# A change to a kernel

A Trainium2 kernel in raw Bass. Each change is traced through the code before it is run; then its result is given, and at the end why.

## The reference

~~~python
import numpy as np
import jax
import jax.numpy as jnp
def _softmax(x, axis=-1):
    return jax.nn.softmax(x, axis=axis)
def _gelu(x):
    return jax.nn.gelu(x, approximate=True)
def _silu(x):
    return jax.nn.silu(x)
def _sigmoid(x):
    return jax.nn.sigmoid(x)
def _layernorm(x, axis=-1, eps=1e-05):
    m = jnp.mean(x, axis=axis, keepdims=True)
    v = jnp.var(x, axis=axis, keepdims=True)
    return (x - m) / jnp.sqrt(v + eps)
def _scatter_add(tgt, idx, src, axis=0):
    return tgt.at[idx].add(src)
def _segment_sum(src, seg, n):
    return jax.ops.segment_sum(src, seg, n)
kernel_name = 'mk_rec_standalone_d1_rec_r8_6164b9'
def setup_inputs(seed: int=0):
    np.random.seed(seed)
    _w = jnp.asarray
    def _rec_inputs():
        import jax
        import jax.numpy as jnp
        _rk = jax.random.key(seed)
        r_x = -7.10856e-05 + 0.999911 * jax.random.normal(jax.random.fold_in(_rk, 1), (2048, 64, 128), jnp.float32)
        return r_x
    r_x = _rec_inputs()
    def _L0_rec_setup():
        import jax, jax.numpy as jnp
        import numpy as np
        B, M, D, DP = (1024, 64, 128, 128)
        key = jax.random.key(seed)
        kx, kq, kk, kv, kr = jax.random.split(key, 5)
        scale = 1.0 / np.sqrt(D)
        return {'x': jax.random.normal(kx, (B, M, D), dtype=jnp.float32), 'Wq': jax.random.normal(kq, (D, DP), dtype=jnp.float32) * scale, 'Wk': jax.random.normal(kk, (D, DP), dtype=jnp.float32) * scale, 'Wv': jax.random.normal(kv, (D, DP), dtype=jnp.float32) * scale, 'Wr': jax.random.normal(kr, (D, DP), dtype=jnp.float32) * scale}
    _L0_rec_all = _L0_rec_setup()
    _L0_rec_in = {k: v for k, v in _L0_rec_all.items() if k in ('Wq', 'Wk', 'Wv', 'Wr')}
    del _L0_rec_all
    return {'r_x': r_x, 'L0_rec_Wq': _L0_rec_in['Wq'], 'L0_rec_Wk': _L0_rec_in['Wk'], 'L0_rec_Wv': _L0_rec_in['Wv'], 'L0_rec_Wr': _L0_rec_in['Wr']}
def reference(r_x, L0_rec_Wq, L0_rec_Wk, L0_rec_Wv, L0_rec_Wr):
    import jax
    import jax.numpy as jnp
    def _L0_rec_ref(x, Wq, Wk, Wv, Wr):
        import jax, jax.numpy as jnp
        import numpy as np
        B, M, D, DP = (1024, 64, 128, 128)
        q = jnp.einsum('bmd,de->bme', x, Wq)
        k = jnp.einsum('bmd,de->bme', x, Wk)
        v = jnp.einsum('bmd,de->bme', x, Wv)
        r = jnp.einsum('bmd,de->bme', x, Wr)
        scores = jnp.einsum('bme,bne->bmn', q, k)
        alphas = jax.nn.softmax(scores, axis=2)
        new_e = jnp.einsum('bmn,bne->bme', alphas, v)
        return jax.nn.relu(r + new_e)
    y = _L0_rec_ref(r_x, L0_rec_Wq, L0_rec_Wk, L0_rec_Wv, L0_rec_Wr)
    return y
_drawn_inputs = setup_inputs
def setup_inputs(seed=0):
    import zlib
    import numpy as np
    out = dict(_drawn_inputs(seed))
    spreads = {}
    factors = {}
    for name, (base, spread) in spreads.items():
        noise = np.random.default_rng([zlib.crc32(name.encode()), seed]).standard_normal(out[name].shape)
        drawn = base * np.exp(spread * noise) if base else spread * noise
        out[name] = jnp.asarray(drawn.astype(out[name].dtype))
    for name, factor in factors.items():
        out[name] = (out[name] * factor).astype(out[name].dtype)
    return out
~~~

## The kernel

This version passes the check below.

~~~python
from contextlib import ExitStack
import concourse.bass as bass
from concourse import mybir
def recommender_self_attention(
    nc: bass.Bass,
    x: bass.AP,
    Wq: bass.AP,
    Wk: bass.AP,
    Wv: bass.AP,
    Wr: bass.AP,
    out: bass.AP,
):
    fp32 = mybir.dt.float32
    fp32r = mybir.dt.float32r
    ALU = mybir.AluOpType
    ACT = mybir.ActivationFunctionType
    AX = mybir.AxisListType
    B, M, D = x.shape
    P = 128
    T = 2
    PAIRS = B * M // (P * T)
    C = 2
    SLOTS = 3
    U = C * SLOTS
    SC, RC, VC, PC = 0, P, 2 * P, 3 * P
    W3 = 3 * P
    ROUND_A = 2
    ROUND_Z = (PAIRS - 2) // U
    x_chunks = x.flatten_outer_dims().rearrange("(c t p) d -> c p t d", p=P, t=C * T)
    out_chunks = out.flatten_outer_dims().rearrange("(c t p) d -> c p t d", p=P, t=C * T)
    with ExitStack() as ctx:
        def sb(name, shape, dtype=fp32):
            return ctx.enter_context(nc.sbuf_tensor(name, shape, dtype))
        def sem(name):
            return ctx.enter_context(nc.semaphore(name))
        w_in = sb("w_in", [P, 4, D])
        w_t = sb("w_t", [P, 2, D])
        ident = sb("ident", [P, P])
        g_hi = sb("g_hi", [P, D], fp32r)
        g_lo = sb("g_lo", [P, D], fp32r)
        x_in = sb("x_in", [P, SLOTS, C * T, D])
        xt_hi = sb("xt_hi", [P, 3, T * P], fp32r)
        xt_lo = sb("xt_lo", [P, 3, T * P], fp32r)
        mv_hi = sb("mv_hi", [P, 2, T, W3], fp32r)
        mv_lo = sb("mv_lo", [P, 2, T, W3], fp32r)
        scores = sb("scores", [P, 2, T, M])
        shifted = sb("shifted", [P, 2, T, M])
        probs = sb("probs", [P, 2, T, M])
        row_max = sb("row_max", [P, 2, T, 1])
        row_sum = sb("row_sum", [P, 2, T, 1])
        row_inv = sb("row_inv", [P, 2, T, 1])
        p_norm = sb("p_norm", [P, 2, T, M])
        diag_t = sb("diag_t", [P, 2, T, P])
        v_sb = sb("v_sb", [P, 3, T, D])
        y_out = sb("y_out", [P, SLOTS, C * T, D])
        xt_ps = ctx.enter_context(nc.psum_tensor("xt_ps", [P, 512], fp32))
        t_ps = ctx.enter_context(nc.psum_tensor("t_ps", [P, 512], fp32))
        prod = ctx.enter_context(nc.psum_tensor("prod", [P, 3, T, 512], fp32))
        weights_loaded = sem("weights_loaded")
        ident_ready = sem("ident_ready")
        zeros_ready = sem("zeros_ready")
        w_t_ready = sem("w_t_ready")
        w_t_copied = sem("w_t_copied")
        g_ready = sem("g_ready")
        g_hi_ready = sem("g_hi_ready")
        w_hi_ready = sem("w_hi_ready")
        split_ready = sem("split_ready")
        x_loaded = [sem(f"x_loaded_{s}") for s in range(SLOTS)]
        y_stored = [sem(f"y_stored_{s}") for s in range(SLOTS)]
        xt_ready = sem("xt_ready")
        xt_hi_ready = sem("xt_hi_ready")
        xt_lo_ready = sem("xt_lo_ready")
        t_ready = sem("t_ready")
        t_hi_ready = sem("t_hi_ready")
        t_lo_ready = sem("t_lo_ready")
        prod_ready = sem("prod_ready")
        scores_copied = sem("scores_copied")
        v_copied = sem("v_copied")
        max_ready = sem("max_ready")
        shift_ready = sem("shift_ready")
        exp_ready = sem("exp_ready")
        sum_ready = sem("sum_ready")
        inv_ready = sem("inv_ready")
        p_ready = sem("p_ready")
        pt_ready = sem("pt_ready")
        pt0_copied = sem("pt0_copied")
        pt1_copied = sem("pt1_copied")
        y_ready = sem("y_ready")
        y0_copied = sem("y0_copied")
        y1_copied = sem("y1_copied")
        block = ctx.enter_context(nc.Block())
        def exists(j):
            return not isinstance(j, int) or 0 <= j < PAIRS
        def past(j, n):
            return not isinstance(j, int) or j >= n
        def run(engine, step, first, end):
            for i in range(first, ROUND_A * U):
                step(i, i // U, i % U)
            with engine.Fori(ROUND_A, ROUND_Z) as k:
                i = engine.snap(k * U)
                for r in range(U):
                    step(i + r, k, r)
            for i in range(ROUND_Z * U, end):
                step(i, i // U, i % U)
        @block.sync
        def _(sp):
            for n, w in enumerate((Wq, Wk, Wr, Wv)):
                sp.dma_start(w_in[:, n, :], w).then_inc(weights_loaded, 16)
            def load(c, s):
                sp.dma_start(x_in[:, s], x_chunks[c]).then_inc(x_loaded[s], 16)
            def store(c, s):
                sp.wait_ge(y0_copied, (c + 1) * C)
                sp.wait_ge(y1_copied, (c + 1) * C)
                sp.dma_start(out_chunks[c], y_out[:, s]).then_inc(y_stored[s], 16)
            def reload(c, s):
                sp.wait_ge(xt_ready, (c + 1 - SLOTS) * C)
                load(c, s)
            chunks = PAIRS // C
            for c in range(SLOTS):
                load(c, c)
            for c in range(SLOTS, 2 * SLOTS):
                reload(c, c - SLOTS)
            loop_end = chunks // SLOTS * SLOTS
            with sp.Fori(2, chunks // SLOTS) as k:
                for s in range(SLOTS):
                    store((k - 2) * SLOTS + s, s)
                    reload(k * SLOTS + s, s)
            for c in range(loop_end, chunks):
                reload(c, c % SLOTS)
            for c in range(loop_end - 2 * SLOTS, chunks):
                store(c, c % SLOTS)
            for s in range(SLOTS):
                sp.wait_ge(y_stored[s], 16 * len(range(s, chunks, SLOTS)))
        @block.tensor
        def _(pe):
            pe.wait_ge(weights_loaded, 64)
            pe.wait_ge(ident_ready, 1)
            for n in range(2):
                last = pe.transpose(xt_ps[:, n * P:(n + 1) * P], w_in[:, n, :], ident[:])
            last.then_inc(w_t_ready, 1)
            pe.wait_ge(w_t_copied, 1)
            pe.matmul(t_ps[:, 0:D], w_t[:, 1, :], w_t[:, 0, :], start=True, stop=True).then_inc(g_ready, 1)
            pe.wait_ge(split_ready, 2)
            def transpose_x(j, k, r):
                if r % C == 0:
                    pe.wait_ge(x_loaded[r // C], k * 16 + 16)
                if past(j, 1):
                    pe.wait_ge(xt_lo_ready, j)
                for t in range(T):
                    last = pe.transpose(xt_ps[:, t * P:(t + 1) * P], x_in[:, r // C, r % C * T + t, :], ident[:])
                last.then_inc(xt_ready, 1)
            def project_t(j, r):
                pe.wait_ge(xt_hi_ready, j + 1)
                pe.wait_ge(xt_lo_ready, j + 1)
                if past(j, 1):
                    pe.wait_ge(t_lo_ready, j)
                o = t_ps[:, 0:T * P]
                pe.matmul(o, g_hi[:], xt_hi[:, r % 3], start=True, stop=False)
                pe.matmul(o, g_lo[:], xt_hi[:, r % 3], start=False, stop=False)
                pe.matmul(o, g_hi[:], xt_lo[:, r % 3], start=False, stop=True).then_inc(t_ready, 1)
            def transpose_p(j, r):
                pe.wait_ge(p_ready, j + 1)
                pe.wait_ge(v_copied, j + 1)
                pe.matmul(prod[:, r % 3, 0, PC:PC + P], p_norm[:, r % 2].rearrange("p a b -> p (a b)"), ident[:],
                          is_transpose=True, start=False, stop=True, skip_group_check=True).then_inc(pt_ready, 1)
            def product(j, r):
                pe.wait_ge(t_hi_ready, j + 1)
                pe.wait_ge(t_lo_ready, j + 1)
                for t in range(T):
                    if past(j, 3):
                        pe.wait_ge((y0_copied, y1_copied)[t], j - 2)
                    o = prod[:, r % 3, t, 0:W3]
                    xh = xt_hi[:, r % 3, t * P:(t + 1) * P]
                    xl = xt_lo[:, r % 3, t * P:(t + 1) * P]
                    pe.matmul(o, xh, mv_hi[:, r % 2, t], start=True, stop=False, skip_group_check=True)
                    pe.matmul(o, xh, mv_lo[:, r % 2, t], start=False, stop=False, skip_group_check=True)
                    last = pe.matmul(o, xl, mv_hi[:, r % 2, t], start=False, stop=False, skip_group_check=True)
                    last.then_inc(prod_ready, 1)
            def attend(j, r):
                pe.wait_ge(pt0_copied, j + 1)
                pe.wait_ge(pt1_copied, j + 1)
                for t in range(T):
                    pe.matmul(prod[:, r % 3, t, RC:RC + D], diag_t[:, r % 2, t], v_sb[:, r % 3, t],
                              start=False, stop=True, skip_group_check=True).then_inc(y_ready, 1)
            def step(i, k, r):
                if exists(i + 2):
                    transpose_x(i + 2, k + (r + 2) // U, (r + 2) % U)
                if exists(i + 1):
                    project_t(i + 1, (r + 1) % U)
                if exists(i - 2):
                    transpose_p(i - 2, (r - 2) % U)
                if exists(i):
                    product(i, r)
                if exists(i - 2):
                    attend(i - 2, (r - 2) % U)
            run(pe, step, -2, PAIRS + 2)
        @block.scalar
        def _(act):
            act.wait_ge(zeros_ready, 2)
            act.wait_ge(weights_loaded, 64)
            for s in range(2):
                for t in range(T):
                    last = act.copy(mv_hi[:, s, t, RC:W3], w_in[:, 2:4, :].rearrange("p a b -> p (a b)"))
            last.then_inc(w_hi_ready, 1)
            act.wait_ge(w_t_ready, 1)
            act.copy(w_t[:].rearrange("p a b -> p (a b)"), xt_ps[:, 0:2 * P]).then_inc(w_t_copied, 1)
            act.wait_ge(g_ready, 1)
            act.copy(g_hi[:], t_ps[:, 0:D]).then_inc(g_hi_ready, 1)
            def copy_scores(j, r):
                if past(j, 2):
                    act.wait_ge(shift_ready, j - 1)
                for t in range(T):
                    act.wait_ge(prod_ready, j * T + t + 1)
                    for b in range(2):
                        rows = slice(b * M, (b + 1) * M)
                        act.copy(scores[t * M:(t + 1) * M, r % 2, b], prod[rows, r % 3, t, rows])\
                           .then_inc(scores_copied, 1)
            def copy_v(j, r):
                if past(j, 3):
                    act.wait_ge(y_ready, (j - 2) * T)
                act.copy(v_sb[:, r % 3], prod[:, r % 3, :, VC:VC + D]).then_inc(v_copied, 1)
            def round_xt(j, r):
                act.wait_ge(xt_ready, j + 1)
                if past(j, 3):
                    act.wait_ge(prod_ready, (j - 2) * T)
                act.copy(xt_hi[:, r % 3], xt_ps[:, 0:T * P]).then_inc(xt_hi_ready, 1)
            def round_t(j, r):
                act.wait_ge(t_ready, j + 1)
                if past(j, 2):
                    act.wait_ge(prod_ready, (j - 1) * T)
                act.copy(mv_hi[:, r % 2, :, SC:SC + P],
                         t_ps[:, 0:T * P].rearrange("p (t c) -> p t c", t=T)).then_inc(t_hi_ready, 1)
            def exponentials(j, r):
                act.wait_ge(shift_ready, j + 1)
                if past(j, 2):
                    act.wait_ge(p_ready, j - 1)
                act.activation(probs[:, r % 2], shifted[:, r % 2], ACT.Exp).then_inc(exp_ready, 1)
            def copy_pt(j, r):
                act.wait_ge(pt_ready, j + 1)
                if past(j, 2):
                    act.wait_ge(y_ready, (j - 1) * T)
                rows = slice(0, M)
                act.copy(diag_t[rows, r % 2, :, rows],
                         prod[rows, r % 3, 0, PC:PC + P].rearrange("p (t m) -> p t m", t=T)).then_inc(pt0_copied, 1)
            def finish(j, k, r):
                act.wait_ge(y_ready, j * T + 1)
                if r % C == 0 and past(j, U):
                    act.wait_ge(y_stored[r // C], k * 16)
                act.activation(y_out[:, r // C, r % C * T], prod[:, r % 3, 0, RC:RC + D],
                               ACT.Relu).then_inc(y0_copied, 1)
            def step(i, k, r):
                if exists(i - 1):
                    copy_scores(i - 1, (r - 1) % U)
                if exists(i - 3):
                    finish(i - 3, k + (r - 3) // U, (r - 3) % U)
                if exists(i + 2):
                    round_xt(i + 2, (r + 2) % U)
                if exists(i - 1):
                    exponentials(i - 1, (r - 1) % U)
                if exists(i + 1):
                    round_t(i + 1, (r + 1) % U)
                if exists(i - 2):
                    copy_pt(i - 2, (r - 2) % U)
                if exists(i - 1):
                    copy_v(i - 1, (r - 1) % U)
            run(act, step, -2, PAIRS + 3)
        @block.vector
        def _(dve):
            dve.wait_ge(zeros_ready, 2)
            dve.wait_ge(w_hi_ready, 1)
            for s in range(2):
                for t in range(T):
                    last = dve.tensor_tensor(mv_lo[:, s, t, RC:W3], w_in[:, 2:4, :].rearrange("p a b -> p (a b)"),
                                             mv_hi[:, s, t, RC:W3], ALU.subtract)
            last.then_inc(split_ready, 1)
            dve.wait_ge(g_hi_ready, 1)
            dve.tensor_tensor(g_lo[:], t_ps[:, 0:D], g_hi[:], ALU.subtract).then_inc(split_ready, 1)
            def maximum(j, r):
                dve.wait_ge(scores_copied, j * 4 + 4)
                dve.tensor_reduce(row_max[:, r % 2], scores[:, r % 2], AX.X, ALU.max).then_inc(max_ready, 1)
            def shift(j, r):
                dve.wait_ge(max_ready, j + 1)
                dve.tensor_tensor(shifted[:, r % 2], scores[:, r % 2],
                                  row_max[:, r % 2].broadcast_to([P, T, M]), ALU.subtract).then_inc(shift_ready, 1)
            def rest_of_xt(j, r):
                dve.wait_ge(xt_hi_ready, j + 1)
                dve.tensor_tensor(xt_lo[:, r % 3], xt_ps[:, 0:T * P], xt_hi[:, r % 3],
                                  ALU.subtract).then_inc(xt_lo_ready, 1)
            def rest_of_t(j, r):
                dve.wait_ge(t_hi_ready, j + 1)
                dve.tensor_tensor(mv_lo[:, r % 2, :, SC:SC + P], t_ps[:, 0:T * P].rearrange("p (t c) -> p t c", t=T),
                                  mv_hi[:, r % 2, :, SC:SC + P], ALU.subtract).then_inc(t_lo_ready, 1)
            def sums(j, r):
                dve.wait_ge(exp_ready, j + 1)
                dve.tensor_reduce(row_sum[:, r % 2], probs[:, r % 2], AX.X, ALU.add).then_inc(sum_ready, 1)
            def inverses(j, r):
                dve.wait_ge(sum_ready, j + 1)
                dve.reciprocal(row_inv[:, r % 2], row_sum[:, r % 2]).then_inc(inv_ready, 1)
            def finish(j, k, r):
                dve.wait_ge(y_ready, j * T + 2)
                if r % C == 0 and past(j, U):
                    dve.wait_ge(y_stored[r // C], k * 16)
                dve.tensor_scalar(y_out[:, r // C, r % C * T + 1], prod[:, r % 3, 1, RC:RC + D],
                                  0.0, None, ALU.max).then_inc(y1_copied, 1)
            def copy_pt(j, r):
                dve.wait_ge(pt_ready, j + 1)
                if past(j, 2):
                    dve.wait_ge(y_ready, (j - 1) * T)
                rows = slice(M, 2 * M)
                dve.tensor_copy(diag_t[rows, r % 2, :, rows],
                                prod[rows, r % 3, 0, PC:PC + P].rearrange("p (t m) -> p t m", t=T))\
                   .then_inc(pt1_copied, 1)
            def step(i, k, r):
                if exists(i - 1):
                    maximum(i - 1, (r - 1) % U)
                    shift(i - 1, (r - 1) % U)
                if exists(i - 3):
                    finish(i - 3, k + (r - 3) // U, (r - 3) % U)
                if exists(i - 2):
                    copy_pt(i - 2, (r - 2) % U)
                if exists(i - 1):
                    sums(i - 1, (r - 1) % U)
                if exists(i + 2):
                    rest_of_xt(i + 2, (r + 2) % U)
                if exists(i - 1):
                    inverses(i - 1, (r - 1) % U)
                if exists(i + 1):
                    rest_of_t(i + 1, (r + 1) % U)
            run(dve, step, -2, PAIRS + 3)
        @block.gpsimd
        def _(pool):
            pool.memset(ident[:], 0.0).then_inc(zeros_ready, 1)
            pool.memset(diag_t[:], 0.0).then_inc(zeros_ready, 1)
            pool.wait_ge(zeros_ready, 2)
            pool.affine_select(out=ident[:], in_=ident[:], compare_op=ALU.not_equal, fill=1.0, base=0,
                               pattern=[[-1, P]], channel_multiplier=1).then_inc(ident_ready, 1)
            def normalise(j, r):
                pool.wait_ge(inv_ready, j + 1)
                if past(j, 2):
                    pool.wait_ge(pt_ready, j - 1)
                pool.tensor_tensor(p_norm[:, r % 2], probs[:, r % 2],
                                   row_inv[:, r % 2].broadcast_to([P, T, M]), ALU.mult).then_inc(p_ready, 1)
            def step(i, k, r):
                if exists(i):
                    normalise(i, r)
            run(pool, step, 0, PAIRS)
_INS = ['r_x', 'L0_rec_Wq', 'L0_rec_Wk', 'L0_rec_Wv', 'L0_rec_Wr']
def kernel(**inputs):
    import numpy as _np
    import concourse.bacc as _bacc
    from concourse import mybir as _mybir
    from concourse.bass_utils import run_bass_kernel_spmd as _run
    nc = _bacc.Bacc("TRN2", target_bir_lowering=False, num_devices=1)
    arrays, args = {}, []
    for name in _INS:
        a = _np.ascontiguousarray(inputs[name])
        arrays[f"in_{name}_dram"] = a
        args.append(nc.dram_tensor(f"in_{name}_dram", a.shape, _mybir.dt.from_np(a.dtype), kind="ExternalInput").ap())
    x = arrays["in_r_x_dram"]
    args.append(nc.dram_tensor("out_0_dram", x.shape, _mybir.dt.from_np(x.dtype), kind="ExternalOutput").ap())
    recommender_self_attention(nc, *args)
    r = _run(nc, [arrays], core_ids=[0])
    return r.results[0]["out_0_dram"]
~~~

## The check

Each version is built for the chip and then run in the instruction-level simulator with its race detector on. The run must end, and the outputs must be finite and agree with the reference within bounds. A version can fail by a data race, a semaphore race, a deadlock, NaN or inf, wrong values, a read of memory that it has not written, or a refusal by the build. The simulator fills memory that was never written with NaN and refuses most reads of bytes that still belong to an earlier tile.

## Change 1, to the kernel above

~~~diff
--- before.py
+++ after.py
@@ -19,7 +19,7 @@
     P = 128
     T = 2
     PAIRS = B * M // (P * T)
-    C = 2
+    C = 4
     SLOTS = 3
     U = C * SLOTS
     SC, RC, VC, PC = 0, P, 2 * P, 3 * P
@@ -56,7 +56,8 @@
         xt_ps = ctx.enter_context(nc.psum_tensor("xt_ps", [P, 512], fp32))
         t_ps = ctx.enter_context(nc.psum_tensor("t_ps", [P, 512], fp32))
         prod = ctx.enter_context(nc.psum_tensor("prod", [P, 3, T, 512], fp32))
-        weights_loaded = sem("weights_loaded")
+        qk_loaded = sem("qk_loaded")
+        rv_loaded = sem("rv_loaded")
         ident_ready = sem("ident_ready")
         zeros_ready = sem("zeros_ready")
         w_t_ready = sem("w_t_ready")
@@ -64,7 +65,8 @@
         g_ready = sem("g_ready")
         g_hi_ready = sem("g_hi_ready")
         w_hi_ready = sem("w_hi_ready")
-        split_ready = sem("split_ready")
+        w_lo_ready = sem("w_lo_ready")
+        g_lo_ready = sem("g_lo_ready")
         x_loaded = [sem(f"x_loaded_{s}") for s in range(SLOTS)]
         y_stored = [sem(f"y_stored_{s}") for s in range(SLOTS)]
         xt_ready = sem("xt_ready")
@@ -104,8 +106,8 @@
                 step(i, i // U, i % U)
         @block.sync
         def _(sp):
-            for n, w in enumerate((Wq, Wk, Wr, Wv)):
-                sp.dma_start(w_in[:, n, :], w).then_inc(weights_loaded, 16)
+            for n, w in enumerate((Wq, Wk)):
+                sp.dma_start(w_in[:, n, :], w).then_inc(qk_loaded, 16)
             def load(c, s):
                 sp.dma_start(x_in[:, s], x_chunks[c]).then_inc(x_loaded[s], 16)
             def store(c, s):
@@ -126,21 +128,21 @@
                     store((k - 2) * SLOTS + s, s)
                     reload(k * SLOTS + s, s)
             for c in range(loop_end, chunks):
+                store(c - 2 * SLOTS, c % SLOTS)
                 reload(c, c % SLOTS)
-            for c in range(loop_end - 2 * SLOTS, chunks):
+            for c in range(chunks - 2 * SLOTS, chunks):
                 store(c, c % SLOTS)
             for s in range(SLOTS):
                 sp.wait_ge(y_stored[s], 16 * len(range(s, chunks, SLOTS)))
         @block.tensor
         def _(pe):
-            pe.wait_ge(weights_loaded, 64)
+            pe.wait_ge(qk_loaded, 32)
             pe.wait_ge(ident_ready, 1)
             for n in range(2):
                 last = pe.transpose(xt_ps[:, n * P:(n + 1) * P], w_in[:, n, :], ident[:])
             last.then_inc(w_t_ready, 1)
             pe.wait_ge(w_t_copied, 1)
             pe.matmul(t_ps[:, 0:D], w_t[:, 1, :], w_t[:, 0, :], start=True, stop=True).then_inc(g_ready, 1)
-            pe.wait_ge(split_ready, 2)
             def transpose_x(j, k, r):
                 if r % C == 0:
                     pe.wait_ge(x_loaded[r // C], k * 16 + 16)
@@ -150,10 +152,11 @@
                     last = pe.transpose(xt_ps[:, t * P:(t + 1) * P], x_in[:, r // C, r % C * T + t, :], ident[:])
                 last.then_inc(xt_ready, 1)
             def project_t(j, r):
-                pe.wait_ge(xt_hi_ready, j + 1)
                 pe.wait_ge(xt_lo_ready, j + 1)
                 if past(j, 1):
                     pe.wait_ge(t_lo_ready, j)
+                else:
+                    pe.wait_ge(g_lo_ready, 1)
                 o = t_ps[:, 0:T * P]
                 pe.matmul(o, g_hi[:], xt_hi[:, r % 3], start=True, stop=False)
                 pe.matmul(o, g_lo[:], xt_hi[:, r % 3], start=False, stop=False)
@@ -164,8 +167,9 @@
                 pe.matmul(prod[:, r % 3, 0, PC:PC + P], p_norm[:, r % 2].rearrange("p a b -> p (a b)"), ident[:],
                           is_transpose=True, start=False, stop=True, skip_group_check=True).then_inc(pt_ready, 1)
             def product(j, r):
-                pe.wait_ge(t_hi_ready, j + 1)
                 pe.wait_ge(t_lo_ready, j + 1)
+                if not past(j, 1):
+                    pe.wait_ge(w_lo_ready, 4)
                 for t in range(T):
                     if past(j, 3):
                         pe.wait_ge((y0_copied, y1_copied)[t], j - 2)
@@ -196,12 +200,10 @@
             run(pe, step, -2, PAIRS + 2)
         @block.scalar
         def _(act):
+            for n, w in enumerate((Wr, Wv)):
+                act.dma_start(w_in[:, 2 + n, :], w).then_inc(rv_loaded, 16)
             act.wait_ge(zeros_ready, 2)
-            act.wait_ge(weights_loaded, 64)
-            for s in range(2):
-                for t in range(T):
-                    last = act.copy(mv_hi[:, s, t, RC:W3], w_in[:, 2:4, :].rearrange("p a b -> p (a b)"))
-            last.then_inc(w_hi_ready, 1)
+            act.activation(probs[:, 0, 0, 0:1], diag_t[:, 0, 0, 0:1], ACT.Exp)
             act.wait_ge(w_t_ready, 1)
             act.copy(w_t[:].rearrange("p a b -> p (a b)"), xt_ps[:, 0:2 * P]).then_inc(w_t_copied, 1)
             act.wait_ge(g_ready, 1)
@@ -257,24 +259,27 @@
                     round_xt(i + 2, (r + 2) % U)
                 if exists(i - 1):
                     exponentials(i - 1, (r - 1) % U)
+                if exists(i - 2):
+                    copy_pt(i - 2, (r - 2) % U)
                 if exists(i + 1):
                     round_t(i + 1, (r + 1) % U)
-                if exists(i - 2):
-                    copy_pt(i - 2, (r - 2) % U)
                 if exists(i - 1):
                     copy_v(i - 1, (r - 1) % U)
             run(act, step, -2, PAIRS + 3)
         @block.vector
         def _(dve):
             dve.wait_ge(zeros_ready, 2)
-            dve.wait_ge(w_hi_ready, 1)
-            for s in range(2):
-                for t in range(T):
-                    last = dve.tensor_tensor(mv_lo[:, s, t, RC:W3], w_in[:, 2:4, :].rearrange("p a b -> p (a b)"),
-                                             mv_hi[:, s, t, RC:W3], ALU.subtract)
-            last.then_inc(split_ready, 1)
+            dve.wait_ge(rv_loaded, 32)
+            w_rv = w_in[:, 2:4, :].rearrange("p a b -> p (a b)")
+            copies = [(s, t) for s in range(2) for t in range(T)]
+            for s, t in copies:
+                dve.tensor_copy(mv_hi[:, s, t, RC:W3], w_rv).then_inc(w_hi_ready, 1)
+            for n, (s, t) in enumerate(copies):
+                dve.wait_ge(w_hi_ready, n + 1)
+                dve.tensor_tensor(mv_lo[:, s, t, RC:W3], w_rv, mv_hi[:, s, t, RC:W3], ALU.subtract)\
+                   .then_inc(w_lo_ready, 1)
             dve.wait_ge(g_hi_ready, 1)
-            dve.tensor_tensor(g_lo[:], t_ps[:, 0:D], g_hi[:], ALU.subtract).then_inc(split_ready, 1)
+            dve.tensor_tensor(g_lo[:], t_ps[:, 0:D], g_hi[:], ALU.subtract).then_inc(g_lo_ready, 1)
             def maximum(j, r):
                 dve.wait_ge(scores_copied, j * 4 + 4)
                 dve.tensor_reduce(row_max[:, r % 2], scores[:, r % 2], AX.X, ALU.max).then_inc(max_ready, 1)
~~~

### Trace

**Step 1. The diff, in order.**
- `C = 4`: U goes 6→12, `x_in` and `y_out` chunks double, and all chunk and slot arithmetic changes.
- `weights_loaded` becomes `qk_loaded` and `rv_loaded`; `split_ready` becomes `w_lo_ready` and `g_lo_ready`.
- SP loads only Wq and Wk; its tail interleaves store and reload.
- PE waits `qk_loaded` 32 and drops the `split_ready` wait. `project_t` drops `xt_hi_ready` and adds `g_lo_ready` at j=0. `product` drops `t_hi_ready` and adds `w_lo_ready` 4 at j=0.
- ACT issues the Wr and Wv DMAs, drops the `mv_hi` weight copies, and adds a one-column Exp from `diag_t` to `probs`.
- ACT `copy_pt` moves ahead of `round_t`.
- DVE makes the four `mv_hi` copies and then four subtractions.

**Step 2. Loop counts.** PAIRS = 2048·64/256 = 512. U = 12 and `ROUND_Z` = 510//12 = 42. Python steps run to i=23, the hardware loop covers 24..503, and the tail starts at 504. U is a multiple of 2, 3 and 4, so `r % 2`, `r % 3` and `r // C` match the real pair number. In the loop, i+2 ≤ 505 and i−3 ≥ 21, so treating `exists` as true and `past(j, U)` (12) as true is right. `not past(j, 1)` is false for register values, and j=0 occurs only as a Python integer at i=0 or i=−1.

**Step 3. Space.** `x_in` is 3·8·128·4 = 12288 bytes per partition, and so is `y_out`. Each grew by 6 KiB, far from the roughly 208 KiB usable. PSUM is untouched at 1+1+6 = 8 banks.

**Step 4. Does SP cover every chunk?** chunks = 128 and `loop_end` = 126. Loads 0..2 and reloads 3..5 come first. At k=2 the loop stores 0..2 and reloads 6..8; at k=20 it stores 54..56 and reloads 60..62; at k=41 it stores 117..119 and reloads 123..125. The tail does store 120, reload 126, store 121, reload 127; `range(chunks - 2 * SLOTS, chunks)` then stores 122..127. Each chunk is stored once. Slots agree, because `c - 2*SLOTS` and c are equal mod 3.

**Step 5. Are the slot guards right at C=4?** `reload` waits `xt_ready ≥ (c−2)·4`, which means every pair of chunk c−3 has been transposed. For chunk 127 that is 500 = pairs 0..499, and chunk 124 ends at pair 499. `transpose_x(508)` has k=42 and r=4, so it waits `x_loaded[1]` ≥ 688. Slot 1 receives chunks 1,4,..,127, which is 43 loads and 688. A later load on one slot semaphore is issued only after the earlier load has been waited for by PE, so two loads cannot mix their increments. `finish` at chunk 3k+s waits 16k, which is k earlier stores of that slot. The final waits are 43, 43 and 42 stores.

**Step 6. Could stores and reloads block compute?** The first finish of chunk c is step 4c+3 and needs store c−3. SP reaches that store after reload c+2, which needs `xt_ready` 4c; the last of those transposes is issued at PE step 4c−3. `transpose_x(4c)` at step 4c−2 needs load c, which follows store c−6, whose last copies are at step 4c−18. The chain always points backwards, in the new tail too.

**Step 7. Weights.** PE reads `w_in[:, 0..1]` after `qk_loaded` 32, the full sum of two DMAs. DVE reads `w_in[:, 2:4]` after `rv_loaded` 32, again the full sum. The Trainium skill's page on DMA warns that partial counts of a shared semaphore prove nothing; only full totals are used here. ACT no longer reads `w_in`. A DMA from ACT is HWDGE, with no cast and no transpose, so it is legal.

**Step 8. DVE setup.** Copies 1..4 each increment `w_hi_ready`, and subtraction n waits n+1. All increments come from one FIFO engine, so count n+1 means copy n has landed; this supplies a semaphore wait, which the skill's VectorE page names among the cures for a stale same-engine read after write. Operands are SBUF, start at partition 0 and have shape [128,256]. The output is fp32r, a dtype DVE already writes in `mv_lo`. If its rounding differed from ACT's, the subtraction would still take the remainder of what was written.

**Step 9. Dropped PE waits.** For `project_t`, `rest_of_xt` has `dve.wait_ge(xt_hi_ready, j + 1)` before it raises `xt_lo_ready`, so the latter implies the former. At j=0, `g_lo_ready` follows `g_hi_ready`, covering both g tensors and ACT's and DVE's reads of `t_ps` before it is overwritten. Later pairs follow in PE order and wait `t_lo_ready`. For `product`, `rest_of_t` waits `t_hi_ready` similarly. At j=0, `w_lo_ready` 4 covers all four `mv_lo` pieces, and DVE had waited for all four `mv_hi` copies; both parities are therefore ready before j=1.

**Step 10. Early `transpose_x(0)`.** It overwrites `xt_ps`, which held the weight transposes. Does ACT still read them? PE has passed `pe.wait_ge(w_t_copied, 1)`, raised by that reading copy. DVE's `g_lo` may run beside it, but reads `t_ps`, another bank. `transpose_x(1)` waits `xt_lo_ready` 1.

**Step 11. The added Exp.** It reads `diag_t[:, 0, 0, 0:1]` after `zeros_ready` 2, so the memset is complete and the result is exp(0)=1. It writes a `probs` column with no increment. `exponentials(0)` overwrites that column on the same FIFO engine. Between them, ACT's later `copy` into `w_t` raises `w_t_copied`, and the chain through PE and DVE returns as `shift_ready`, so the first write is long finished. DVE reads `probs` only after `exp_ready`. DVE's `copy_pt` writes rows 64..127, columns 64..127, not column 0. ACT's own `copy_pt` write at rows 0..63 is later on that same queue and waits `pt_ready`, downstream of the same chain.

**Step 12. Moved `copy_pt`.** At ACT step i it waits `pt_ready` i−1. PE's `transpose_p(i−2)` follows `project_t(i+1)`, which needs `xt_lo` of i+1 and `t_lo` of i, both DVE step i−1. It also needs `v_copied` of i−2 (ACT step i−1) and `p_ready` of i−2, fed by DVE's inverse at step i−1. Is `round_t(i+1)` needed by any of these? No; its first user is `rest_of_t(i+1)`, then `product(i+1)` at PE step i+1. At i=2, `copy_pt(0)` needs pair 0's probabilities and `project_t(3)`, which needs t of pair 2, rounded at step 1. No cycle forms.

**Step 13. Banks after the move.** `copy_pt(i−2)` reads slot (i−2)%3 while PE's `product(i)` writes another slot. `attend(i−2)` waits both `pt0_copied` and `pt1_copied`. DVE's half uses the upper two quadrants; the skill says different quadrants of one bank do not collide. `round_t` still waits `t_ready`, and DVE's `rest_of_t` reads `t_ps` only after `t_hi_ready`.

**Step 14. Weighing.** No fault was found. The riskiest new access is PE's read of the DVE-written weight part of `mv_hi`, closed by `pe.wait_ge(w_lo_ready, 4)`. The unsignalled Exp write comes next, closed by ACT's order and the later `shift_ready` wait. The forecast is a pass, with small residual doubt over the DVE copy to fp32r.

Verdict before the run: it passes the check (chance of passing: 91 in 100).

### Result

The version passed the check.

## Why change 1 passed

A near version deadlocked:

~~~text
DeadlockException: Deadlock detected!
simulate(): machine quiescent with 19 timeline(s) still parked — deadlock:
  Core 0: SP waits for PE, PE waits for ACT, ACT waits for SP.
  The program has branches, so an instruction said to be still to come may never run.
  Core 0: SP is stuck at I-146 (DMACopy, kernel.py:110): xt_ready (Sem115) is 498 and must be >= 500. PE I-766 (Matmult, kernel.py:150) adds 1 on each pass of its loop, and PE is stuck in that loop at I-866; 17 more instructions would add to it.
  Core 0: PE is stuck
~~~

From that version to this one (the hunks that bear on the fault; 10 others are left out):

~~~diff
--- before.py
+++ after.py
@@ -127,6 +129,7 @@
                     reload(k * SLOTS + s, s)
             for c in range(loop_end, chunks):
+                store(c - 2 * SLOTS, c % SLOTS)
                 reload(c, c % SLOTS)
-            for c in range(loop_end - 2 * SLOTS, chunks):
+            for c in range(chunks - 2 * SLOTS, chunks):
                 store(c, c % SLOTS)
             for s in range(SLOTS):
~~~

The riskiest place is SP's tail. With C = 4 there are 128 chunks, so `loop_end` is 126 and two chunks remain. In the near version both reloads come before store 120.

`reload(127)` waits for `xt_ready` 500. ACT's `finish(492)`, at step 495, waits for `y_stored[0]` ≥ 41·16 = 656, the 41st store of slot 0, which is chunk 120. ACT sits there before `round_xt(497)`. PE has transposed pairs 0..497, so the count is 498, as the message says; its next wait on ACT is likely `y0_copied` ≥ 493 in `product(495)`. That gives the reported ring: SP waits for PE, PE for ACT, ACT for SP.

`store(c - 2 * SLOTS, c % SLOTS)` puts store 120 before reload 126 and store 121 before reload 127, continuing the loop's order. Store 120 then needs only 484 copies by each of ACT and DVE, pairs 0..483.

In the original, with C = 2, 256 chunks left one. `reload(255)` needs 506 transposes, reached at PE step 503, while the finish that needs store 249 is pair 504 at step 507.

The deciding rule comes from the code: SP blocks in order at each `wait_ge`. The message confirms it.

On a chip. No chip run of this version is shown, and a pass in the simulator leaves that open.

The trace in hindsight. The forecast was right. Steps 4 and 6 decided it: the new tail stores each chunk once, and every wait points backwards, "in the new tail too". Step 6 gave this general chain without walking chunk 123, pair 492, where the near version stopped. Step 14 named the weight part of `mv_hi` as the riskiest access and passed over the tail that the near run shows to be the fragile place. Step 8 left open the DVE copy to fp32r: the build accepted it and the values agreed.

To carry over. When a chunk size changes the number of chunks left over after a loop, walk the tail's waits for each remaining chunk: a reload queued ahead of the store that frees an output slot can wait on compute that itself waits for that store.
